# A change to a kernel

A Trainium2 kernel in raw Bass. Each change is traced through the code before it is run; then its result is given, and at the end why.

## The inputs

The reference program's inputs, by name, type and shape:

~~~text
L0_attn_x: float32 [2, 4096, 256]
L0_attn_time_mix_k: float32 [256]
L0_attn_time_mix_v: float32 [256]
L0_attn_time_mix_r: float32 [256]
L0_attn_W_k: float32 [256, 256]
L0_attn_W_v: float32 [256, 256]
L0_attn_W_r: float32 [256, 256]
L0_attn_W_o: float32 [256, 256]
L0_attn_time_decay: float32 [256]
L0_attn_time_first: float32 [256]
L0_ffn_w1_w: float32 [1024, 256]
L0_ffn_w1_s: float32 [1024]
L0_ffn_w2_w: float32 [1024, 256]
L0_ffn_w2_s: float32 [1024]
L0_ffn_h1_w: float32 [1024, 1024]
L0_ffn_h1_s: float32 [1024]
L0_ffn_h2_w: float32 [1024, 1024]
L0_ffn_h2_s: float32 [1024]
L0_ffn_w3_w: float32 [256, 1024]
L0_ffn_w3_s: float32 [256]
~~~

## The kernel

This version passes the check below. Parts that the changes do not touch are left out, as marked.

~~~python
import itertools
from contextlib import ExitStack
import numpy as np
from concourse import mybir
F32 = mybir.dt.float32
F32R = mybir.dt.float32r
BF16 = mybir.dt.bfloat16
U16 = mybir.dt.uint16
I32 = mybir.dt.int32
ALU = mybir.AluOpType
ACT = mybir.ActivationFunctionType
AX_X = mybir.AxisListType.X
P = 128
# ... lines 14 to 21 left out
class Tally:
    def __init__(self, ctx, nc, name, per, unit=1, ahead=1, like=None):
        self.sem = like.sem if like else ctx.enter_context(nc.semaphore(name))
        self.per, self.unit, self.ahead = per, unit, ahead
    def start(self, eng):
        eng.sem_inc(self.sem, self.per * self.unit)
    def at(self, tile, k=None):
        k = self.per if k is None else k
        return tile * (self.per * self.unit) + (self.ahead * self.per + k) * self.unit
    def add(self, instruction):
        instruction.then_inc(self.sem, self.unit)
        return instruction
class Chain:
    def __init__(self, ctx, nc, name, per=0):
        self.sem = ctx.enter_context(nc.semaphore(name))
# ... lines 37 to 45 left out
class Mixing:
    def __init__(self, ctx, nc, chunks, seqs, halves, seg, banks, tok, dve_chain, pool_chain, ahead, seqs_ahead, like=None):
# ... lines 48 to 56 left out
        def by_seq(name, per, same):
            return Tally(ctx, nc, name, per, 1, seqs_ahead, same)
        self.pe_xT = by_chunk("pe_xT", chunks, like and like.pe_xT)
        self.pe_kvr = by_chunk("pe_kvr", 3 * chunks, like and like.pe_kvr)
# ... lines 61 to 63 left out
        self.act_kvr = by_chunk("act_kvr", 3 * chunks, like and like.act_kvr)
        self.act_exp = by_chunk("act_exp", 5, like and like.act_exp)
        self.act_x2 = by_chunk("act_x2", chunks, like and like.act_x2)
        self.act_seed = by_seq("act_seed", n_seqs, like and like.act_seed)
        self.act_x1 = by_seq("act_x1", n_seqs, like and like.act_x1)
        self.act_norm1 = by_seq("act_norm1", blocks, like and like.act_norm1)
        self.act_norm2 = by_seq("act_norm2", blocks, like and like.act_norm2)
        self.dve_mix = by_chunk("dve_mix", 3 * chunks, like and like.dve_mix)
# ... lines 72 to 77 left out
def build(nc, x, vectors, w_mix, w_ffn, s3, out):
    n_seq, T, D = x.shape
    DC = D // P
    H = 1024
    HC = H // P
    TILE = 512
    SEG = TILE // n_seq
    HALVES = SEG // P
    NB = TILE // P
    NT = T // SEG
# ... lines 88 to 90 left out
    HALF = Q // 2
    QC = HC // 2
# ... lines 93 to 99 left out
    with ExitStack() as ctx:
        def sb(name, shape, dt=F32):
            return ctx.enter_context(nc.sbuf_tensor(name, shape, dt))
        def overlay(name, shape, dt):
            with nc.sbuf_tensor(name, shape, dt) as t:
                return t
        def tally(name, per, unit=1, ahead=1):
            return Tally(ctx, nc, name, per, unit, ahead)
        NW = 2 * W12 + W3
        CHECKS = (4, 2, 1 + 8, 2 * 4)
        CHECK_AT = (0, 4, 6, 15)
        DONE = (4, 6, 17, 23)
        w_rnd = sb("w_rnd", [P, NW], F32R)
# ... lines 113 to 118 stand in the diff
        mix_k = sb("mix_k", [P, DC, TILE])
        mix_v = sb("mix_v", [P, DC, TILE])
        mix_r = sb("mix_r", [P, DC, TILE])
        x2_hi = overlay("x2_hi", [P, DC, TILE], F32R)
        k_sb = sb("k_sb", [P, DC, TILE])
        x2_lo = overlay("x2_lo", [P, DC, TILE], F32R)
        r_sb = sb("r_sb", [P, DC, TILE])
        v_sb = sb("v_sb", [P, DC, TILE])
        x1_next = sb("x1_next", [P, NB, D])
        fresh = sb("fresh", [P, DC, TILE])
        early = overlay("early", [P, 2, NB * D], F32)
        parts = sb("parts", [P, 2, QC, SEG])
        stage2 = overlay("stage2", [P, 4 * Q], F32)
        blocks8 = sb("blocks8", [P, 8, QC, SEG])
        stage1 = overlay("stage1", [P, 7 * Q], F32)
        op_hi = sb("op_hi", [P, STEPS, QC, SEG], F32R)
        op_lo = sb("op_lo", [P, STEPS, QC, SEG], F32R)
        norm_first = early[:, 0, :]
        unused = early[:, 1, :].bitcast(BF16)
        vec = sb("vec", [P, vectors.shape[1]])
        s3_row = sb("s3_row", [P, D])
        ident = sb("ident", [P, P])
        carry_x = sb("carry_x", [P, DC, n_seq, 1])
        carry_p = sb("carry_p", [P, DC, n_seq, 1])
        carry_q = sb("carry_q", [P, DC, n_seq, 1])
        stats = sb("stats", [P, NB, 6])
        moments = sb("moments", [P, NB, 2])
        var_eps = sb("var_eps", [P, NB])
        minus_half = sb("minus_half", [P, NB])
        mean_neg = sb("mean_neg", [P, NB])
        rstd = sb("rstd", [P, NB])
        offset = sb("offset", [P, NB])
        zeros = sb("zeros", [P, NB])
        low_sums = sb("low_sums", [P, sum(CHECKS)])
        low_max = sb("low_max", [1, len(CHECKS)])
        ones = sb("ones", [P, 1])
        general = sb("general", [1, len(CHECKS)], I32)
        warm_act = sb("warm_act", [P, NB])
        acc0, acc1, acc2 = (ctx.enter_context(nc.psum_tensor(f"acc{i}", [P, 1024], F32)) for i in range(3))
        att = ctx.enter_context(nc.psum_tensor("att", [P, 1024], F32))
        BANK = [t[:, 512 * h:512 * (h + 1)] for t in (acc0, acc1, acc2, att) for h in range(2)]
        PAIRS = [(BANK[a], BANK[a + 1]) for a in (0, 4, 6, 2, 0, 4, 2, 4)]
# ... lines 161 to 172 left out
        def operands(t):
            return LAST_OPERANDS if isinstance(t, int) and t == NT - 1 else OPERANDS
        PLAIN_STEPS = 2 * 2 * 4
        PLAIN_WEIGHTS = (A11, A12, A21, A22)
        PLAIN_OPERANDS = ((B11, T1), (B21, B22))
        PLAIN_BANKS = [((acc2, att), (acc0, acc1)), ((acc2, acc0), (acc2, acc0))]
        GATE_BANKS = [[BANK[b] for b in order] for order in ((4, 5, 6, 7, 2, 3, 1, 6), (0, 1, 4, 5, 2, 3, 4, 5))]
        FIRST_BANKS = ([BANK[b] for b in (6, 7, 4, 5)], BANK[0:4])
# ... lines 181 to 186 stand in the diff
        def flat(slot):
            return slot.rearrange("p c o -> p (c o)").bitcast(F32)
        scratch = nc.dram_tensor("scratch", [2, STEPS + 1, 2, P, HALF], F32, kind="Internal").ap()
        w_plain = nc.dram_tensor("w_plain", [P, W3], F32, kind="Internal").ap()
        tmk, tmv, tmr, decay, first = (vec[:, DC * j:DC * (j + 1)] for j in range(5))
        s1, s2, sh1, sh2 = (vec[:, 5 * DC + HC * j:5 * DC + HC * (j + 1)] for j in range(4))
        norm_ch = norm[:].rearrange("p (c t) -> p c t", c=DC)
        out_tok = mix_v[:].rearrange("p c t -> p (c t)").rearrange("p (b d) -> p b d", b=NB)
        def by_seq(ap):
            return ap.rearrange("p c (n t) -> p c n t", n=n_seq)
        def by_block(ap):
            return ap.rearrange("p (b d) -> p b d", b=NB)
        now, before = seq[:, :, :, 1:], seq[:, :, :, 0:SEG]
# ... lines 200 to 206 left out
        ld_vec, ld_wm = (ctx.enter_context(nc.semaphore(n)) for n in ("ld_vec", "ld_wm"))
        ld_first = [ctx.enter_context(nc.semaphore(f"ld_first{n}")) for n in range(n_seq)]
        ld_w, through_w3, ld_s3 = (ctx.enter_context(nc.semaphore(n)) for n in ("ld_w", "through_w3", "ld_s3"))
        ld_raw = [[ctx.enter_context(nc.semaphore(f"ld_raw{l + 1}_{k}")) for k in range(4)] for l in range(2)]
        ld_eighth = [ctx.enter_context(nc.semaphore(f"ld_eighth{l + 1}")) for l in range(2)]
        sums = [ctx.enter_context(nc.semaphore(f"sums{l + 1}")) for l in range(2)]
        st_block = [[ctx.enter_context(nc.semaphore(f"st_block{l + 1}_{k}")) for k in range(4)] for l in range(2)]
        st_sum = [[ctx.enter_context(nc.semaphore(f"st_sum{l + 1}_{k}")) for k in range(4)] for l in range(2)]
        setup_pool = ctx.enter_context(nc.semaphore("setup_pool"))
        setup_dve = ctx.enter_context(nc.semaphore("setup_dve"))
        setup_ident = ctx.enter_context(nc.semaphore("setup_ident"))
        spare = ctx.enter_context(nc.semaphore("spare"))
        flag_sum = ctx.enter_context(nc.semaphore("flag_sum"))
        flag_set = ctx.enter_context(nc.semaphore("flag_set"))
        low_done = ctx.enter_context(nc.semaphore("low_done"))
        ld_stage = ctx.enter_context(nc.semaphore("ld_stage"))
# ... lines 223 to 226 left out
        AREA = [part_of(stage2, 4 * HALF), part_of(stage2, 6 * HALF), part_of(stage1, 4 * HALF), part_of(stage1, 11 * HALF)]
        S3_, S1_, S2_, S4_ = AREA
        STAGE = [part_of(stage2, 0), part_of(stage2, 2 * HALF)]
        FIRST_BLOCKS = (A11_, A12_, A21_, A22_)
        first_chains = Chain(ctx, nc, "first_dve_chain"), Chain(ctx, nc, "first_pool_chain")
        FIRST = [Mixing(ctx, nc, DC, range(1), HALVES, SEG, FIRST_BANKS[0], by_block(norm_first), *first_chains, ahead=0, seqs_ahead=0)]
        FIRST.append(Mixing(ctx, nc, DC, range(1, 2), HALVES, SEG, FIRST_BANKS[1], by_block(norm_first), *first_chains, ahead=1, seqs_ahead=1,
                            like=FIRST[0]))
        WHOLE = Mixing(ctx, nc, DC, range(n_seq), HALVES, SEG, [BANK[b] for b in (6, 7, 6, 7)], by_block(norm[:]),
                       Chain(ctx, nc, "dve_chain", 36), Chain(ctx, nc, "pool_chain", 4), ahead=1, seqs_ahead=0, like=FIRST[0])
        pe_a, pe_b, pe_half, pe_w3 = (tally(n, k) for n, k in (("pe_a", HC), ("pe_b", HC), ("pe_half", HALF_STEPS), ("pe_w3", 2)))
        act_silu, act_hi01, act_hi23, act_hi45, act_hi6 = (tally(n, k) for n, k in (
            ("act_silu", HC), ("act_hi01", 2), ("act_hi23", 2), ("act_hi45", 2), ("act_hi6", 1)))
        dve_prod, dve_t1, dve_t23, dve_t4, dve_lo01, dve_lo23, dve_lo45, dve_lo6 = (tally(n, k) for n, k in (
            ("dve_prod", HC), ("dve_t1", 2), ("dve_t23", 2), ("dve_t4", 1), ("dve_lo01", 2), ("dve_lo23", 2), ("dve_lo45", 2), ("dve_lo6", 1)))
        act_p1, act_p5, act_u2 = (tally(n, 2) for n in ("act_p1", "act_p5", "act_u2"))
        dve_c12, dve_c22 = tally("dve_c12", 2), tally("dve_c22", 2)
        act_g11, act_g12, act_g22, act_g21 = (tally(n, 2 * QC) for n in ("act_g11", "act_g12", "act_g22", "act_g21"))
        dve_t1b, dve_t23b, dve_t4b = (tally(n, 1) for n in ("dve_t1b", "dve_t23b", "dve_t4b"))
        act_hiB11, act_hiT1, act_hiT23, act_hiB22, act_hiB21, act_hiT4 = (tally(f"act_hi{n}", 1) for n in (
            "B11", "T1", "T23", "B22", "B21", "T4"))
        dve_loB11, dve_loT1, dve_loT23, dve_loB22, dve_loB21, dve_loT4 = (tally(f"dve_lo{n}", 1) for n in (
            "B11", "T1", "T23", "B22", "B21", "T4"))
        act_hiG11, act_hiG12, act_hiG22, act_hiG21 = (tally(f"act_hiG{n}", 1) for n in (11, 12, 22, 21))
        dve_loG11, dve_loG12, dve_loG22, dve_loG21 = (tally(f"dve_loG{n}", 1) for n in (11, 12, 22, 21))
# ... lines 252 to 257 stand in the diff
        st_x1 = tally("st_x1", n_seq, 16)
        dve_last, st_last, pe_block = (ctx.enter_context(nc.semaphore(n)) for n in ("dve_last", "st_last", "pe_block"))
        first_scan = ctx.enter_context(nc.semaphore("first_scan"))
        first_wo = ctx.enter_context(nc.semaphore("first_wo"))
        first_x1 = ctx.enter_context(nc.semaphore("first_x1"))
        first_num = ctx.enter_context(nc.semaphore("first_num"))
        first_y = ctx.enter_context(nc.semaphore("first_y"))
        first_var = ctx.enter_context(nc.semaphore("first_var"))
        first_rstd = ctx.enter_context(nc.semaphore("first_rstd"))
        first_gate, first_silu, first_prod = (tally(n, HC, ahead=0) for n in ("first_gate", "first_silu", "first_prod"))
        pool_hi = tally("pool_hi", 8, ahead=0)
        first_hi, first_lo, first_rows = (tally(n, 4, ahead=0) for n in ("first_hi", "first_lo", "first_rows"))
        GATE, SILU, PROD = (first_gate, pe_b), (first_silu, act_silu), (first_prod, dve_prod)
        block = ctx.enter_context(nc.Block())
        @block.sync
        def _(sp):
            st_x1.start(sp)
# ... lines 275 to 282 left out
            def keep_x1(t, parts=None):
                sp.wait_ge(WHOLE.act_x1.sem, WHOLE.act_x1.at(t))
                stand_alone(sp, spare, t)
                for n in range(n_seq):
                    st_x1.add(sp.dma_start(out_tiles[n, t], x1_next[:, HALVES * n:HALVES * (n + 1), :]))
# ... lines 288 to 290 left out
            def fill(n, src):
                ld_ring[n % SLOTS].add(sp.dma_start(ring[:, n % SLOTS, :, :].rearrange("p c o -> p (c o)").bitcast(F32), src))
# ... lines 293 to 295 left out
            def load_plain(l, n):
                if l == 0:
                    block = FIRST_BLOCKS[n // 2]
                    src = AREA[block][:, HALF * (n % 2):HALF * (n % 2 + 1)]
                    sp.wait_ge(ld_raw[0][block], 16)
                else:
                    src = scratch[1, PLAIN_WEIGHTS[n // 2], n % 2]
                    sp.wait_ge(st_block[1][n // 2], 16)
                if n < SLOTS:
                    fill(n, src)
                else:
                    sp.dma_start(flat(eighth[l]), src).then_inc(ld_eighth[l], 16)
# ... lines 308 to 319 left out
            def to_scratch(l, step, src, stored):
                sp.dma_start(scratch[l, step].rearrange("h p f -> p h f"), src.rearrange("p (h f) -> p h f", h=2)).then_inc(stored, 16)
# ... lines 322 to 326 left out
            def keep_blocks(l, parts):
                for k in parts:
                    if l == 0:
                        sp.wait_ge(ld_raw[0][FIRST_BLOCKS[k]], 16)
                    src = AREA[FIRST_BLOCKS[k]] if l == 0 else raw_block(1, FIRST_BLOCKS[k])
                    to_scratch(l, PLAIN_WEIGHTS[k], src, st_block[l][k])
            def store_sum(l, k):
                step, src = ((S1, S1_), (S3, S3_), (S2, S2_), (S4, S4_))[k]
# ... lines 335 to 339 left out
            sp.dma_start(wm[:], w_mix).then_inc(ld_wm, 16)
# ... lines 341 to 403 left out
        def _(pe):
            for t in (pe_a, pe_b, pe_half, pe_w3):
                t.start(pe)
            def keep_warm(n, moving, bank=BANK[3]):
# ... lines 408 to 412 left out
            def transpose_x(s, t):
                pe.wait_ge(s.act_norm1.sem, s.act_norm1.at(t))
                for c in range(DC):
                    for b in s.blocks:
                        mm = transposed(s, s.banks[c], b, c)
                    s.pe_xT.add(mm)
            def project(s, t, chunks=range(3 * DC)):
                for j in chunks:
                    which, e = divmod(j, DC)
                    src = (mix_k, mix_v, mix_r)[which]
                    pe.wait_ge(s.dve_mix.sem, s.dve_mix.at(t, (which + 1) * DC))
                    if s is WHOLE and j >= 2:
                        pe.wait_ge(s.act_kvr.sem, s.act_kvr.at(t, j - 1))
                    elif j >= 4:
                        pe.wait_ge(s.act_kvr.sem, s.act_kvr.at(t, j - 3))
                    for c in range(DC):
# ... lines 429 to 434 stand in the diff
                    for c in range(DC):
                        if c == 0:
                            pe.wait_ge(first_y, 1 + FIRST.index(s))
                        else:
                            pe.wait_ge(s.dve_y.sem, s.dve_y.at(t))
                        for b, bank in zip(s.blocks, WO_BANKS[FIRST.index(s)]):
                            mm = pe.matmul(bank[:, s.cols], v_sb[:, c, b * P:(b + 1) * P], wm[:, 3, c, :], start=False, stop=(c == DC - 1),
                                           skip_group_check=True)
                            if c == DC - 1 and b == s.blocks[0]:
                                mm.then_inc(first_wo, 1)
                    s.pe_wo.add(mm)
                    return
                pe.wait_ge(s.dve_y.sem, s.dve_y.at(t))
                for b in s.blocks:
                    for c in range(DC):
                        mm = pe.matmul(s.banks[b // 2][:, (b % 2) * D:(b % 2 + 1) * D], v_sb[:, c, b * P:(b + 1) * P],
                                       wm[:, 3, c, :], start=False, stop=(c == DC - 1), skip_group_check=True)
                    if b % 2:
                        s.pe_wo.add(mm)
            def transpose_x2(s, t):
                pe.wait_ge(s.act_x1.sem, s.act_x1.at(t))
                if s is not WHOLE:
                    for k, b in enumerate(s.blocks):
                        pe.wait_ge(s.act_norm2.sem, s.act_norm2.at(t, k + 1))
                        for c in range(DC):
                            mm = transposed(s, s.banks[2 + c], b, c)
                            if k:
                                s.pe_x2T.add(mm)
                    return
                pe.wait_ge(s.act_norm2.sem, s.act_norm2.at(t))
                for c in range(DC):
                    for b in s.blocks:
                        mm = transposed(s, s.banks[2 + c], b, c)
                    s.pe_x2T.add(mm)
            def mlp(exact, part):
# ... lines 470 to 472 left out
                def gate(i, chunks=range(HC)):
                    pe.wait_ge(WHOLE.dve_x2.sem, WHOLE.dve_x2.at(i))
                    for m, j in itertools.product(chunks, range(2)):
# ... lines 476 to 484 left out
                        for c in range(DC):
                            pe.matmul(bank[:], w[:, c, m * P:(m + 1) * P], act(x2_hi[:, c, :]), start=(c == 0), stop=False)
                            mm = pe.matmul(bank[:], w[:, c, m * P:(m + 1) * P], act(x2_lo[:, c, :]), start=False, stop=(c == DC - 1))
                        done.add(mm)
                def step(i, l, s, halves=(0, 1)):
                    k = operands(i)[l][s]
                    begins = k in (B11, T1)
                    bank = {B11: X[l], T1: Z, B21: Y[l], T2: X[l], B22: Z, T3: X[l], T4: X[l]}[k]
                    for h in halves:
                        n = 2 * STEPS * l + 2 * s + h
                        pe.wait_ge(ld_ring[n % SLOTS].sem, ld_ring[n % SLOTS].at(i, n // SLOTS + 1))
                        if l == 0 and k == T4:
                            pe.wait_ge(dve_lo6.sem, dve_lo6.at(i))
                        elif l == 0:
                            rest = {B11: dve_lo01, T1: dve_lo01, B21: dve_lo23, B22: dve_lo23, T2: dve_lo45, T3: dve_lo45}[k]
                            pe.wait_ge(rest.sem, rest.at(i, h + 1))
                        else:
                            rest = {B11: dve_loB11, T1: dve_loT1, B21: dve_loB21, B22: dve_loB22, T2: dve_loT23, T3: dve_loT23, T4: dve_loT4}[k]
                            pe.wait_ge(rest.sem, rest.at(i))
                        if h == 0:
                            free(i, l, k)
                        for c in (2 * h, 2 * h + 1):
                            for m in range(QC):
                                w = ring[:, n % SLOTS, c % 2, m * P:(m + 1) * P]
                                out = bank[:, m * SEG:(m + 1) * SEG]
                                pe.matmul(out, act(w), act(op_hi[:, k, c, :]), start=(begins and c == 0 and m % 2 == 0), stop=False,
                                          skip_group_check=True)
                                mm = pe.matmul(out, act(w), act(op_lo[:, k, c, :]), start=False, stop=(c == QC - 1), skip_group_check=True)
                        pe_half.add(mm)
# ... lines 514 to 528 left out
                def accumulate(b, k, chunks, start, bank=None):
                    bank = Z[:, b * D:(b + 1) * D] if bank is None else bank
                    for c in range(QC):
                        at = (b % 2) * P
                        pe.matmul(bank, act(op_hi[:, k, c, at:at + P]), w3[:, chunks + c, :], start=(start and c == 0), stop=False,
                                  skip_group_check=True)
                        mm = pe.matmul(bank, act(op_lo[:, k, c, at:at + P]), w3[:, chunks + c, :], start=False,
# ... lines 536 to 580 left out
                def gate_first(n, chunks=range(HC)):
                    s = FIRST[n]
                    pe.wait_ge(s.dve_x2.sem, s.dve_x2.at(0))
                    for m in chunks:
# ... lines 585 to 587 left out
                        if n == 0 and m in (4, 5):
                            pe.wait_ge(FIRST[1].act_kvr.sem, FIRST[1].act_kvr.at(0, m + 1))
# ... lines 590 to 595 left out
                        for j, w in enumerate((w1, w2)):
                            out = bank[:, j * SEG:(j + 1) * SEG]
                            for c in range(DC):
                                pe.matmul(out, w[:, c, m * P:(m + 1) * P], act(x2_hi[:, c, s.cols]), start=(j == 0 and c == 0), stop=False,
                                          skip_group_check=True)
                                mm = pe.matmul(out, w[:, c, m * P:(m + 1) * P], act(x2_lo[:, c, s.cols]), start=False, stop=(c == DC - 1),
                                               skip_group_check=True)
                        GATE[n].add(mm)
                def plain(l, s, block, halves=(0, 1)):
# ... lines 605 to 607 left out
                    for h in halves:
# ... lines 609 to 621 left out
                        for c in (2 * h, 2 * h + 1):
                            for m in range(QC):
                                w = PLAIN_SLOTS[l][n][:, c % 2, m * P:(m + 1) * P]
                                out = bank[:, m * SEG:(m + 1) * SEG]
                                pe.matmul(out, act(w), act(op_hi[:, k, c, :]), start=(block % 2 == 0 and c == 0 and m % 2 == 0), stop=False,
                                          skip_group_check=True)
                                mm = pe.matmul(out, act(w), act(op_lo[:, k, c, :]), start=False, stop=(block % 2 == 1 and c == QC - 1),
                                               skip_group_check=True)
                        if s == 1:
                            pe_half.add(mm)
                    if s == 0 and block % 2 == 1 and 1 in halves:
                        first_rows.add(mm)
# ... lines 634 to 649 left out
                if part == 1:
# ... lines 651 to 660 left out
                    project(WHOLE, 1, [0, 1])
                    plain(0, 1, 2)
                    plain(0, 1, 3)
                    project(WHOLE, 1, [2, 3])
                    sum_flags(2)
                    project(WHOLE, 1, [4, 5])
                    return
                if part == 2:
                    for block in range(4):
                        plain(1, 0, block)
                    plain(1, 1, 0)
                    plain(1, 1, 1)
                    project_out(WHOLE, 1)
                    plain(1, 1, 2)
                    plain(1, 1, 3)
                    first_last()
# ... lines 677 to 682 stand in the diff
                    transpose_x(WHOLE, i + 1)
                    gate(i, [HC - 1])
# ... lines 685 to 702 stand in the diff
                    step(i, 1, 5, [0])
                    project_out(WHOLE, i + 1)
                    step(i, 1, 5, [1])
                    step(i, 1, 6)
                    last(i, lambda: transpose_x2(WHOLE, i + 1))
                i = NT - 1
                gate(i)
                for l in range(2):
                    for s in range(STEPS):
                        step(i, l, s)
# ... lines 713 to 718 left out
            w_k = wm[:, 0, :, :].rearrange("p c d -> p (c d)")
            keep_warm(WARM[1], w_k)
            project(early_seq, 0)
            transpose_x(late_seq, 0)
            pe.wait_ge(early_seq.act_kvr.sem, early_seq.act_kvr.at(0))
            keep_warm(WARM[2], w_k)
            project_out(early_seq, 0)
            project(late_seq, 0, range(2 * DC - 1))
# ... lines 727 to 731 left out
            project(late_seq, 0, range(2 * DC - 1, 3 * DC))
# ... lines 733 to 760 left out
        def _(act):
# ... lines 762 to 764 left out
            def normalise(s, src, done):
                for b in s.blocks:
                    done.add(act.activation(s.tok[:, b, :], src[:, b, :], ACT.Identity, bias=offset[:, b:b + 1], scale=rstd[:, b:b + 1]))
            def ln1(s, t):
                if s is WHOLE:
# ... lines 770 to 773 left out
            def ln2(s, t):
                if s is WHOLE:
# ... lines 776 to 779 left out
                normalise(s, x1_next, s.act_norm2)
            def copy_x(s, t):
                if s is WHOLE:
                    act.wait_ge(s.pool_num.sem, s.pool_num.at(t - 1))
                    act.wait_ge(s.act_x.sem, s.act_x.at(t - 1))
                s.act_x.add(act.activation(seq[:, :, s.seqs, 0:1], carry_x[:, :, s.seqs], ACT.Copy))
                for c in range(DC):
                    act.wait_ge(s.pe_xT.sem, s.pe_xT.at(t, c + 1))
                    s.act_x.add(act.activation(now[:, c, s.seqs], s.banks[c][:].rearrange("p (n t) -> p n t", n=n_seq)[:, s.seqs], ACT.Copy))
                act.wait_ge(s.act_x.sem, s.act_x.at(t, 3))
                s.act_x.add(act.activation(carry_x[:, :, s.seqs], seq[:, :, s.seqs, SEG:SEG + 1], ACT.Copy))
            def copy_kvr(s, t, chunks=range(3 * DC)):
                for j in chunks:
                    which, e = divmod(j, DC)
                    act.wait_ge(s.pe_kvr.sem, s.pe_kvr.at(t, j + 1))
                    if s is not WHOLE and which == 0:
                        act.wait_ge(first_scan, DC * FIRST.index(s) + e + 1)
                    s.act_kvr.add(act.activation((k_sb, v_sb, r_sb)[which][:, e, s.cols], s.banks[KVR_BANK[j]][:, s.cols], ACT.Copy))
            def exp(s, t, k):
                act.wait_ge(s.dve_pre.sem, s.dve_pre.at(t, (1, 2, 3, 4)[k] if isinstance(t, int) and t < 2 else (3, 4, 1, 2)[k]))
                ap, sign = ((fresh, -1.0), (norm_ch, 1.0), (mix_v, 1.0), (mix_k, -1.0))[k]
                s.act_exp.add(act.activation(ap[:, :, s.cols], ap[:, :, s.cols], ACT.Exp, scale=sign))
# ... lines 802 to 808 stand in the diff
                if s is not WHOLE:
                    for b, bank in zip(s.blocks, WO_BANKS[FIRST.index(s)]):
                        seeded = act.activation(bank[:, s.cols], x_in[:, b, :], ACT.Copy)
                    s.act_seed.add(seeded)
                    return
                for j in s.pairs:
                    s.act_seed.add(act.activation(s.banks[j][:].rearrange("p (b d) -> p b d", b=2), x_in[:, 2 * j:2 * j + 2, :], ACT.Copy))
            def copy_x1(s, t):
                if s is WHOLE:
                    act.wait_ge(st_x1.sem, st_x1.at(t - 1))
                if s is not WHOLE:
                    first_bank, second_bank = WO_BANKS[FIRST.index(s)]
                    act.wait_ge(first_wo, 1 + FIRST.index(s))
                    act.activation(x1_next[:, s.blocks[0], :], first_bank[:, s.cols], ACT.Copy).then_inc(first_x1, 1)
                    act.wait_ge(s.pe_wo.sem, s.pe_wo.at(t))
                    s.act_x1.add(act.activation(x1_next[:, s.blocks[1], :], second_bank[:, s.cols], ACT.Copy))
                    return
                for k, j in enumerate(s.pairs):
                    act.wait_ge(s.pe_wo.sem, s.pe_wo.at(t, k + 1))
                    s.act_x1.add(act.activation(x1_next[:, 2 * j:2 * j + 2, :], s.banks[j][:].rearrange("p (b d) -> p b d", b=2), ACT.Copy))
            def round_x2(s, t):
                for c in range(DC):
                    act.wait_ge(s.pe_x2T.sem, s.pe_x2T.at(t, c + 1))
                    s.act_x2.add(act.activation(x2_hi[:, c, s.cols], s.banks[2 + c][:, s.cols], ACT.Copy))
            def silu(i, m):
# ... lines 834 to 836 left out
                act_silu.add(act.activation(fresh[:, m % 2, :], PAIRS[m][0], ACT.Silu, scale=s1[:, m:m + 1]))
            def hi(ks, chunks, done, src=None):
                src = ks if src is None else src
                done.add(act.activation(op_hi[:, ks, chunks, :], blocks8[:, src, chunks, :], ACT.Copy))
# ... lines 841 to 853 left out
            def part(i, l, k, src, dst, done):
                act.wait_ge(pe_half.sem, pe_half.at(i, 2 * STEPS * l + 2 * (operands(i)[l].index(k) + 1)))
                done.add(act.activation(parts[:, dst, :, :], src[:].rearrange("p (m t) -> p m t", m=QC), ACT.Copy))
# ... lines 857 to 926 left out
            def gelu_plain(l, row, s):
                done = ((act_g11, act_g12), (act_g21, act_g22))[row][s]
                src, block = PLAIN_BANKS[l][s][row], PLAIN_OPERANDS[row][s]
# ... lines 930 to 936 left out
            def check_piece(at, src, sem, value):
# ... lines 938 to 1023 left out
            copy_kvr(WHOLE, 1, [0, 1])
# ... lines 1025 to 1027 left out
            copy_kvr(WHOLE, 1, [2])
            gelu_plain(0, 1, 1)
            copy_kvr(WHOLE, 1, [3])
            for k in range(4):
                exp(WHOLE, 1, k)
            copy_kvr(WHOLE, 1, [4, 5])
            exp_r(WHOLE, 1)
# ... lines 1035 to 1052 left out
            with act.Fori(1, NT - 1) as i:
# ... lines 1054 to 1067 left out
                hi45(i, 1)
                copy_kvr(WHOLE, i + 1, [0])
                hi23(i, 1)
                p1(i, 0)
                copy_kvr(WHOLE, i + 1, [1])
                copy_kvr(WHOLE, i + 1, [2])
# ... lines 1074 to 1097 stand in the diff
                g12(i, 1)
                hiG12(i)
                hiT4(i)
                g22(i, 1)
                hiG22(i)
                copy_x1(WHOLE, i + 1)
# ... lines 1104 to 1150 left out
        def _(dve):
# ... lines 1152 to 1176 left out
            def mix_difference(s, t):
                dve.wait_ge(s.act_x.sem, s.act_x.at(t, 1 + DC))
                link(s, dve.tensor_tensor(by_seq(norm_ch)[:, :, s.seqs], now[:, :, s.seqs], before[:, :, s.seqs], ALU.subtract))
                settle(s, t)
            def mix(s, t, which):
                dst, tm = ((mix_k, tmk), (mix_v, tmv), (mix_r, tmr))[which]
                if s is WHOLE and dst is mix_v:
                    dve.wait_ge(sp_stored.sem, sp_stored.at(t - 2))
                if s is WHOLE and dst is mix_r:
                    dve.wait_ge(pe_b.sem, pe_b.at(t - 1))
                for c in range(DC):
                    s.dve_mix.add(dve.scalar_tensor_tensor(
                        by_seq(dst[:])[:, c, s.seqs], by_seq(norm_ch)[:, c, s.seqs], tm[:, c:c + 1], before[:, c, s.seqs],
                        ALU.mult, ALU.add))
            def running_max(s, t, c):
                if c == 0:
                    dve.wait_ge(s.act_kvr.sem, s.act_kvr.at(t, DC))
                    dve.wait_ge(s.dve_mix.sem, s.dve_mix.at(t))
                    link(s, dve.tensor_copy(seq[:, :, s.seqs, 0:1], carry_p[:, :, s.seqs]))
                    settle(s, t)
                for n in s.pairs:
                    link(s, dve.tensor_tensor_scan(
                        now[:, c, n, :], decay[:, c:c + 1].broadcast_to([P, SEG]), by_seq(k_sb[:])[:, c, n, :],
                        carry_p[:, c, n, :], ALU.add, ALU.max))
                if c == DC - 1:
                    settle(s, t)
                    link(s, dve.tensor_copy(carry_p[:, :, s.seqs], seq[:, :, s.seqs, SEG:SEG + 1]))
            def first_running_max(s):
                dve.wait_ge(s.dve_mix.sem, s.dve_mix.at(0))
# ... lines 1206 to 1208 left out
                n = s.pairs[0]
                for c in range(DC):
                    dve.wait_ge(s.pe_kvr.sem, s.pe_kvr.at(0, c + 1))
                    dve.tensor_tensor_scan(
                        now[:, c, n, :], decay[:, c:c + 1].broadcast_to([P, SEG]), s.banks[KVR_BANK[c]][:, s.cols],
# ... lines 1214 to 1219 stand in the diff
                for c in range(DC):
                    link(s, dve.scalar_tensor_tensor(by_seq(mix_k[:])[:, c, s.seqs], k4[:, c], first[:, c:c + 1], p4[:, c], ALU.add, ALU.subtract))
            def next_exponents(s, t):
                k4, p4 = by_seq(k_sb[:])[:, :, s.seqs], before[:, :, s.seqs]
                for c in range(DC):
                    if s is not WHOLE:
                        dve.wait_ge(s.act_kvr.sem, s.act_kvr.at(t, c + 1))
                    link(s, dve.scalar_tensor_tensor(by_seq(norm_ch)[:, c, s.seqs], p4[:, c], decay[:, c:c + 1], k4[:, c], ALU.add, ALU.subtract))
# ... lines 1228 to 1231 left out
            def now_clamps(s, t, k):
                e = mix_k[:, :, s.cols]
                dve.wait_ge(s.pe_kvr.sem, s.pe_kvr.at(t, 2 * DC))
# ... lines 1235 to 1237 left out
            def next_clamps(s, t, k):
                g = norm_ch[:, :, s.cols]
                if s is WHOLE:
# ... lines 1241 to 1247 left out
            def first_exponents(s, t):
                next_exponents(s, t)
                settle(s, t)
                next_clamps(s, t, 0)
                now_exponents(s, t)
                settle(s, t)
# ... lines 1254 to 1259 stand in the diff
                link(s, dve.tensor_tensor(new, new, v_sb[:, :, s.cols], ALU.mult))
            def recurrence(s, t, c):
                if c == 0:
                    settle(s, t)
                    link(s, dve.tensor_copy(seq[:, :, s.seqs, 0:1], carry_q[:, :, s.seqs]))
                for n in s.pairs:
                    link(s, dve.tensor_tensor_scan(
                        now[:, c, n, :], by_seq(norm_ch)[:, c, n, :], by_seq(fresh[:])[:, c, n, :],
                        carry_q[:, c, n, :], ALU.mult, ALU.add))
                if c == DC - 1:
                    settle(s, t)
                    s.dve_q.add(dve.tensor_copy(carry_q[:, :, s.seqs], seq[:, :, s.seqs, SEG:SEG + 1]))
            def denominator(s, t):
                dve.wait_ge(s.act_exp.sem, s.act_exp.at(t, 5 if s is FIRST[1] else 4))
                k_ = k_sb[:, :, s.cols]
                link(s, dve.scalar_tensor_tensor(k_, mix_k[:, :, s.cols], WKV_EPS, mix_v[:, :, s.cols], ALU.add, ALU.add))
# ... lines 1276 to 1281 stand in the diff
            def invert(s, t, chunks=range(DC)):
                for c in chunks:
                    link(s, dve.reciprocal(k_sb[:, c, s.cols], r_sb[:, c, s.cols]))
            def weigh_first(s, c):
                if c == 0:
                    dve.wait_ge(first_num, 1 + FIRST.index(s))
                else:
                    dve.wait_ge(s.pool_num.sem, s.pool_num.at(0))
                    if s is FIRST[0]:
# ... lines 1291 to 1301 left out
            def ln2_statistics(s, t):
                if s is not WHOLE:
                    dve.wait_ge(first_x1, 1 + FIRST.index(s))
                    settle(s, t)
                    link(s, dve.bn_stats(stats[:, s.blocks[0], :], x1_next[:, s.blocks[0], :]))
                    dve.wait_ge(s.act_x1.sem, s.act_x1.at(t))
                    link(s, dve.bn_stats(stats[:, s.blocks[1], :], x1_next[:, s.blocks[1], :]))
# ... lines 1309 to 1313 left out
                statistics(s, t, x1_next)
            def rest_x2(s, t):
                for c in range(DC):
                    dve.wait_ge(s.act_x2.sem, s.act_x2.at(t, c + 1))
                    s.dve_x2.add(dve.tensor_tensor(x2_lo[:, c, s.cols], s.banks[2 + c][:, s.cols], x2_hi[:, c, s.cols].bitcast(F32),
                                                   ALU.subtract))
# ... lines 1320 to 1323 left out
            def prod(i, m):
                dve.wait_ge(act_silu.sem, act_silu.at(i, m + 1))
                dve.wait_ge(pe_b.sem, pe_b.at(i, m + 1))
                dst = blocks8[:, B11::B12 - B11, m, :] if m < QC else blocks8[:, B21:B22 + 1, m - QC, :]
                dve_prod.add(dve.scalar_tensor_tensor(dst, by_half(PAIRS[m][1]), s2[:, m:m + 1], by_half(fresh[:, m % 2, :]),
                                                      ALU.mult, ALU.mult))
            def difference(dst, a, b, chunks):
                return dve.tensor_tensor(blocks8[:, dst, chunks, :], blocks8[:, a, chunks, :], blocks8[:, b, chunks, :], ALU.subtract)
# ... lines 1332 to 1335 left out
            def lo(ks, chunks, done, src=None):
                src = ks if src is None else src
# ... lines 1338 to 1431 left out
            def combine(l, k, dst, a, b, op):
                if k:
                    dve.wait_ge(sums[l], k)
                dve.tensor_tensor(dst, a, b, op).then_inc(sums[l], 1)
            def block_sum(l, k):
# ... lines 1437 to 1448 left out
                dst, a, b, op = ((S1_, a21, a22, ALU.add), (S3_, a11, a21, ALU.subtract), (S2_, S1_, a11, ALU.subtract), (S4_, a12, S2_, ALU.subtract))[k]
# ... lines 1450 to 1455 left out
            def finish_last():
# ... lines 1457 to 1462 left out
                dve.tensor_tensor(pair, pair, x1_next[:, 2:4, :], ALU.add).then_inc(dve_last, 1)
                for b, bank in enumerate((LAST_BLOCK, Z[:, D:2 * D])):
# ... lines 1465 to 1467 left out
                    dve.tensor_tensor(out_tok[:, b, :], out_tok[:, b, :], x1_next[:, b, :], ALU.add).then_inc(dve_last, 1)
# ... lines 1469 to 1587 left out
            with dve.Fori(1, NT - 1) as i:
# ... lines 1589 to 1612 left out
                lo45(i, 1)
                lo23(i, 1)
                t4(i)
                running_max(WHOLE, t, 0)
                running_max(WHOLE, t, 1)
                exponents(WHOLE, t)
# ... lines 1619 to 1633 stand in the diff
                gated_denominator(WHOLE, t)
                invert(WHOLE, t)
                c12(i, 1)
                weigh(WHOLE, t)
                t4b(i)
                c22(i, 1)
# ... lines 1640 to 1690 left out
        def _(pool):
# ... lines 1692 to 1705 left out
            def numerator(s, t):
                if s is not FIRST[1]:
                    pool.wait_ge(s.dve_den.sem, s.dve_den.at(t))
                pool.wait_ge(s.act_exp.sem, s.act_exp.at(t, 5 if s is FIRST[1] else 4))
                pool.wait_ge(s.dve_q.sem, s.dve_q.at(t))
                for cs in ([slice(0, DC)] if s is WHOLE else [slice(c, c + 1) for c in range(DC)]):
                    v_, old_q = v_sb[:, cs, s.cols], by_seq(norm_ch)[:, cs, s.seqs]
                    s.pool_chain.link(pool.tensor_tensor(v_, mix_v[:, cs, s.cols], v_, ALU.mult))
                    weighed = pool.tensor_tensor(old_q, by_seq(mix_k[:])[:, cs, s.seqs], before[:, cs, s.seqs], ALU.mult)
                    if s is FIRST[0] and cs.stop == DC:
# ... lines 1716 to 1733 left out
            def add_out(i, order=(1, 0)):
                pool.wait_ge(st_x1.sem, st_x1.at(i))
# ... lines 1736 to 1748 left out
            pool.memset(carry_p[:], LOWEST).then_inc(setup_pool, 1)
            pool.wait_ge(setup_pool, 2)
            for k, s in enumerate(FIRST):
                first_deviation(s, 1 + k)
            for k, s in enumerate(FIRST):
# ... lines 1754 to 1759 stand in the diff
            hi_plain(0, 0, 1)
            hi_plain(0, 1, 1)
            numerator(WHOLE, 1)
            hi_plain(1, 0, 0)
            hi_plain(1, 1, 0)
# ... lines 1765 to 1805 left out
~~~

## The check

Each version is built for the chip and then run in the instruction-level simulator with its race detector on. The run must end, and the outputs must be finite and agree with the reference within bounds. A version can fail by a data race, a semaphore race, a deadlock, NaN or inf, wrong values, a read of memory that it has not written, or a refusal by the build. The simulator fills memory that was never written with NaN and refuses most reads of bytes that still belong to an earlier tile.

## Change 1, to the kernel above

~~~diff
--- before.py
+++ after.py
@@ -113,6 +113,7 @@
         w_raw = w_rnd[:].bitcast(F32)
         ring = sb("ring", [P, SLOTS, 2, 512], F32R)
         wm = sb("wm", [P, 4, DC, D])
+        wr_sums = sb("wr_sums", [P, 4, P])
         x_in = sb("x_in", [P, NB, D])
         norm = sb("norm", [P, NB * D])
         seq = sb("seq", [P, DC, n_seq, SEG + 1])
@@ -181,6 +182,13 @@
         WO_BANKS = [[BANK[b] for b in pair] for pair in ((6, 7), (3, 1))]
         FLAG_BANK = [BANK[b] for b in (7, 0, 4, 4)]
         LAST_BLOCK = BANK[6][:, 0:D]
+        wr11, wr12, wr21, wr22 = (wm[:, 2, c, e * P:(e + 1) * P] for e in range(2) for c in range(2))
+        wr_s1, wr_s2, wr_s3, wr_s4 = (wr_sums[:, k, :] for k in range(4))
+        r11, r12, r21, r22 = (mix_r[:, c, n * SEG:(n + 1) * SEG] for c in range(2) for n in range(2))
+        r_t1, r_t2, r_t3, r_t4 = (x1_next[:, k, :] for k in range(4))
+        r_p5, r_u2 = r_t1, r_t2
+        R_X, R_Z, R_Y = BANK[6][:, 0:SEG], BANK[7][:, 0:SEG], BANK[7][:, SEG:2 * SEG]
+        r_out = [[r_sb[:, e, n * SEG:(n + 1) * SEG] for n in range(2)] for e in range(2)]
         PAIR_OF, ALL = (slice(0, 2), slice(2, 4)), slice(0, QC)
         eighth = [t[:, T4, :, :].rearrange("p c t -> p (c t)").rearrange("p (c o) -> p c o", c=2) for t in (op_hi, op_lo)]
         PLAIN_SLOTS = [[ring[:, k, :, :] for k in range(SLOTS)] + [eighth[l]] for l in range(2)]
@@ -252,6 +260,8 @@
         dve_fin = tally("dve_fin", 2)
         dve_var, pool_rstd = tally("dve_var", 4), tally("pool_rstd", 2)
         ld_ring = [tally(f"ld_ring{k}", USES, 16) for k in range(SLOTS)]
+        pe_r, act_r, dve_r, dve_tr = (tally(n, k, ahead=0) for n, k in (("pe_r", 4), ("act_r", 3), ("dve_r", 2), ("dve_tr", 4)))
+        sum_r = ctx.enter_context(nc.semaphore("sum_r"))
         ld_x = tally("ld_x", n_seq, 16)
         st_out = tally("st_out", n_seq, 16, ahead=0)
         sp_stored = tally("sp_stored", 1)
@@ -429,6 +439,31 @@
                         mm = pe.matmul(s.banks[KVR_BANK[j]][:, s.cols], wm[:, which, c, e * P:(e + 1) * P], src[:, c, s.cols],
                                        start=(c == 0), stop=(c == DC - 1))
                     s.pe_kvr.add(mm)
+            def r_matmul(out, w, x, start, stop):
+                return pe.matmul(out, w, x, start=start, stop=stop, skip_group_check=True)
+            def r_point(t, k):
+                u = t - 2
+                if k == 0:
+                    pe.wait_ge(WHOLE.dve_mix.sem, WHOLE.dve_mix.at(t))
+                    pe.wait_ge(WHOLE.act_kvr.sem, WHOLE.act_kvr.at(t, 2 * DC))
+                    pe.wait_ge(dve_tr.sem, dve_tr.at(u, 1))
+                    r_matmul(R_Z, wr_s1, r_t1, True, False)
+                    pe_r.add(r_matmul(R_Y, wr11, r11, False, False))
+                if k == 1:
+                    pe.wait_ge(act_r.sem, act_r.at(u, 2))
+                    pe.wait_ge(dve_tr.sem, dve_tr.at(u, 3))
+                    WHOLE.pe_kvr.add(r_matmul(R_X, wr_s2, r_t2, False, False))
+                    mm = r_matmul(R_Y, wr12, r21, False, True)
+                    pe_r.add(mm)
+                if k == 2:
+                    pe.wait_ge(act_r.sem, act_r.at(u, 3))
+                    pe.wait_ge(WHOLE.act_kvr.sem, WHOLE.act_kvr.at(t, 2 * DC + 1))
+                    WHOLE.pe_kvr.add(r_matmul(R_X, wr_s3, r_t3, False, False))
+                    pe_r.add(r_matmul(R_Z, wr_s4, r22, False, True))
+                if k == 3:
+                    pe.wait_ge(dve_r.sem, dve_r.at(u, 1))
+                    pe.wait_ge(dve_tr.sem, dve_tr.at(u, 4))
+                    pe_r.add(r_matmul(R_X, wr22, r_t4, False, True))
             def project_out(s, t):
                 pe.wait_ge(s.act_seed.sem, s.act_seed.at(t))
                 if s is not WHOLE:
@@ -677,6 +712,7 @@
                     return
                 pe.sem_inc(pe_a.sem, HC)
                 pe.sem_inc(pe_half.sem, HALF_STEPS - PLAIN_STEPS)
+                pe.wait_ge(sum_r, 4)
                 with pe.Fori(1, NT - 1) as i:
                     gate(i, range(HC - 1))
                     pe.wait_ge(dve_prod.sem, dve_prod.at(i, 3))
@@ -685,18 +721,20 @@
                     step(i, 0, 0)
                     step(i, 0, 1)
                     project(WHOLE, i + 1, [0, 1, 2])
-                    step(i, 0, 2, [0])
-                    step(i, 0, 2, [1])
-                    project(WHOLE, i + 1, [3])
+                    step(i, 0, 2)
                     step(i, 0, 3)
                     step(i, 0, 4)
                     step(i, 0, 5)
-                    project(WHOLE, i + 1, [4])
-                    step(i, 0, 6)
+                    project(WHOLE, i + 1, [3])
+                    step(i, 0, 6, [0])
+                    r_point(i + 1, 0)
+                    step(i, 0, 6, [1])
                     step(i, 1, 0, [0])
-                    project(WHOLE, i + 1, [5])
+                    r_point(i + 1, 1)
                     step(i, 1, 0, [1])
+                    r_point(i + 1, 2)
                     step(i, 1, 1)
+                    r_point(i + 1, 3)
                     step(i, 1, 2)
                     step(i, 1, 3)
                     step(i, 1, 4)
@@ -802,7 +840,24 @@
             def exp_r(s, t):
                 act.wait_ge(s.act_kvr.sem, s.act_kvr.at(t))
                 s.act_exp.add(act.activation(r_sb[:, :, s.cols], r_sb[:, :, s.cols], ACT.Exp, scale=-1.0))
+            def r_copy(t, k):
+                act.wait_ge(pe_r.sem, pe_r.at(t - 2, (1, 1, 2)[k]))
+                dst, src = ((R_X, R_Y), (r_p5, R_Z), (r_u2, R_X))[k]
+                act_r.add(act.activation(dst, src, ACT.Copy))
+            def r_exp(t, k):
+                if k == 0:
+                    act.wait_ge(pe_r.sem, pe_r.at(t - 2, 2))
+                    WHOLE.act_kvr.add(act.activation(r_out[0][0], R_Y, ACT.Exp, scale=-1.0))
+                if k == 1:
+                    act.wait_ge(pe_r.sem, pe_r.at(t - 2, 4))
+                    WHOLE.act_kvr.add(act.activation(r_out[1][0], R_X, ACT.Exp, scale=-1.0))
+                if k == 2:
+                    act.wait_ge(dve_r.sem, dve_r.at(t - 2))
+                    late_half = by_seq(r_sb[:])[:, :, 1, :]
+                    WHOLE.act_exp.add(act.activation(late_half, late_half, ACT.Exp, scale=-1.0))
             def seed_x(s, t):
+                if s is WHOLE and not isinstance(t, int):
+                    act.wait_ge(dve_r.sem, dve_r.at(t - 2))
                 act.wait_ge(s.act_kvr.sem, s.act_kvr.at(t))
                 if s is FIRST[1]:
                     act.wait_ge(PROD[0].sem, PROD[0].at(0, 7))
@@ -1074,24 +1129,27 @@
                 g11(i, 0)
                 hiB11(i)
                 p5(i, 0)
-                copy_kvr(WHOLE, i + 1, [3])
                 hi6(i)
                 u2(i, 0)
                 exp(WHOLE, i + 1, 0)
                 exp(WHOLE, i + 1, 1)
                 exp(WHOLE, i + 1, 2)
                 g12(i, 0)
+                copy_kvr(WHOLE, i + 1, [3])
                 g22(i, 0)
                 hiB22(i)
                 hiT1(i)
-                copy_kvr(WHOLE, i + 1, [4])
+                r_copy(i + 1, 0)
+                r_copy(i + 1, 1)
                 g21(i, 0)
+                exp(WHOLE, i + 1, 3)
+                r_copy(i + 1, 2)
+                r_exp(i + 1, 0)
                 hiT23(i)
-                exp(WHOLE, i + 1, 3)
                 p1(i, 1)
                 hiB21(i)
-                copy_kvr(WHOLE, i + 1, [5])
-                exp_r(WHOLE, i + 1)
+                r_exp(i + 1, 1)
+                r_exp(i + 1, 2)
                 p5(i, 1)
                 seed_x(WHOLE, i + 1)
                 u2(i, 1)
@@ -1214,6 +1272,20 @@
                         carry_p[:, c, n, :], ALU.add, ALU.max).then_inc(first_scan, 1)
                 dve.wait_ge(first_scan, DC * (FIRST.index(s) + 1))
                 link(s, dve.tensor_copy(carry_p[:, :, s.seqs], seq[:, :, s.seqs, SEG:SEG + 1]))
+            def r_difference(t, k):
+                if k == 0:
+                    dve.wait_ge(WHOLE.dve_mix.sem, WHOLE.dve_mix.at(t))
+                    dve.wait_ge(st_x1.sem, st_x1.at(t - 1))
+                if k == 2:
+                    dve.wait_ge(dve_tr.sem, dve_tr.at(t - 2, 1))
+                if k == 3:
+                    dve.wait_ge(dve_tr.sem, dve_tr.at(t - 2, 3))
+                dst, a, b = ((r_t1, r12, r11), (r_t3, r22, r12), (r_t2, r22, r_t1), (r_t4, r21, r_t2))[k]
+                dve_tr.add(dve.tensor_tensor(dst, a, b, ALU.subtract))
+            def r_sum(t, k):
+                dve.wait_ge(pe_r.sem, pe_r.at(t - 2, 3))
+                dst, a, b = ((r_out[1][1], R_X, r_p5), (r_out[0][1], R_Z, r_u2))[k]
+                dve_r.add(dve.tensor_tensor(dst, a, b, ALU.add))
             def now_exponents(s, t):
                 k4, p4 = by_seq(k_sb[:])[:, :, s.seqs], before[:, :, s.seqs]
                 dve.wait_ge(s.pe_kvr.sem, s.pe_kvr.at(t, DC))
@@ -1254,6 +1326,8 @@
                 now_clamps(s, t, 2)
             def gain(s, t):
                 dve.wait_ge(s.act_exp.sem, s.act_exp.at(t, 2))
+                if s is WHOLE:
+                    dve.wait_ge(s.act_kvr.sem, s.act_kvr.at(t, 2 * DC))
                 if s is FIRST[0]:
                     dve.wait_ge(s.act_kvr.sem, s.act_kvr.at(t, 2 * DC))
                 new = fresh[:, :, s.cols]
@@ -1276,6 +1350,8 @@
             def gated_denominator(s, t):
                 k_, r_ = k_sb[:, :, s.cols], r_sb[:, :, s.cols]
                 dve.wait_ge(s.act_exp.sem, s.act_exp.at(t))
+                if s is WHOLE:
+                    dve.wait_ge(s.act_kvr.sem, s.act_kvr.at(t))
                 settle(s, t)
                 s.dve_den.add(dve.scalar_tensor_tensor(r_, r_, 1.0, k_, ALU.add, ALU.mult))
                 dve.wait_ge(s.dve_den.sem, s.dve_den.at(t))
@@ -1619,15 +1695,21 @@
                 clamps(WHOLE, t)
                 lo6(i)
                 loB11(i)
+                r_difference(t, 0)
+                r_difference(t, 1)
                 c12(i, 0)
-                gain(WHOLE, t)
+                r_difference(t, 2)
+                r_difference(t, 3)
                 c22(i, 0)
                 t1b(i)
+                gain(WHOLE, t)
                 recurrence(WHOLE, t, 0)
                 t23b(i)
                 loT1(i)
                 recurrence(WHOLE, t, 1)
                 loB22(i)
+                r_sum(t, 0)
+                r_sum(t, 1)
                 loT23(i)
                 denominator(WHOLE, t)
                 loB21(i)
@@ -1754,6 +1836,14 @@
                 numerator(s, 0)
                 first_deviation(s, 3 + k)
             pool.sem_inc(WHOLE.pool_chain.sem, WHOLE.pool_chain.per)
+            def r_weights(k, dst, a, b, subtract):
+                if k:
+                    pool.wait_ge(sum_r, k)
+                pool.tensor_tensor(dst, a, b, ALU.subtract if subtract else ALU.add).then_inc(sum_r, 1)
+            r_weights(0, wr_s1, wr21, wr22, False)
+            r_weights(1, wr_s2, wr_s1, wr11, True)
+            r_weights(2, wr_s3, wr11, wr21, True)
+            r_weights(3, wr_s4, wr12, wr_s2, True)
             tile_deviation(1, 1)
             hi_plain(0, 0, 0)
             hi_plain(0, 1, 0)
~~~

### Trace

1. Hunks in diff order.
 - `wr_sums` [P,4,P] F32, 2048 bytes per partition.
 - Names: `wr11..wr22` (slices of `wm`), `wr_s1..4`, `r11..r22` (`mix_r`), `r_t1..4` (`x1_next`), `r_p5`/`r_u2` on `r_t1`/`r_t2`, `R_X` in BANK[6], `R_Z` and `R_Y` in BANK[7], `r_out` in `r_sb`.
 - Tallies `pe_r` 4, `act_r` 3, `dve_r` 2, `dve_tr` 4, and `sum_r`.
 - PE: `r_point` 0 to 3, a wait on `sum_r`, and a loop in which `project` 3 moves behind step (0,5) while `project` 4 and 5 go.
 - ACT: `r_copy`, `r_exp`, an extra wait in `seed_x`, loop order.
 - DVE: `r_difference`, `r_sum`, extra waits in `gain` and `gated_denominator`, loop order.
 - Pool: `r_weights`.

2. Space. The eight plain halves are `SLOTS` plus one `eighth`, so SLOTS is 7; T1..T4 and four B blocks less one give STEPS 7. D = 256 and SEG = 256. Bytes: w_rnd 24576, ring 28672, wm 8192, wr_sums 2048, x_in 4096, norm 4096, seq 4112, mix 12288, k/r/v 12288, x1_next 4096, fresh 4096, parts 8192, blocks8 32768, op_hi and op_lo 57344, vec 168 (if 42 columns), s3_row 1024, ident 512, small ones about 420. The sum is about 208990. The Trainium skill's SBUF page gives about 208 KiB usable, 212992. About 4000 bytes remain.

3. Algebra. `wr` enumerates e outer and c inner, so wr12 is (e0,c1); r12 is (c0, second sequence). S1=A21+A22, S2=S1-A11, S3=A11-A21, S4=A12-S2. T1=r12-r11, T3=r22-r12, T2=r22-T1, T4=r21-T2.
 - Z=S1T1=P5. Y=A11r11, then +A12r21, giving C11.
 - X is seeded with P1; +S2T2 gives U2 (kept in `r_u2`); +S3T3 gives U3; `r_sum` 0 adds P5, which is C22.
 - Z+S4r22, plus U2, is C12 by `r_sum` 1. X+A22T4 is U3+A22(r21-T2), which is C21.
 Destinations `r_out[1][1]`, `[0][1]`, `[0][0]`, `[1][0]` match. The late half gets its exponent in `r_exp` 2. All in F32.

4. Written bits. Does start=False on X accumulate on the ACT seed? `project` 2 wrote all 512 columns of bank 6 with start on c==0, so its bits are set; the PSUM page says ACT writes leave them alone, so S2T2 adds to P1. In bank 7, the start of R_Z clears the bank, then R_Y with start False overwrites. After k0 columns 0:256 and 256:512 are both set, so the later `project_out` over the `seed_x` data also accumulates.

5. Counts for i=1: t=2, u=0. `pe_r` reaches 1,2,3,4 over k0..k3, and 4 more each trip (i=2 waits from 5). `act_r` gets 3, `dve_r` 2, `dve_tr` 4. `pe_kvr` gets 4 from `project` and 2 from k1, k2: 6. `act_kvr` gets 4 copies and `r_exp` 0 and 1: 6. `act_exp` gets four exps and `r_exp` 2: 5. At the last trip i=NT-2, u=NT-3, the same totals hold.

6. Bank conflicts. k0 writes bank 7 after `act_kvr.at(t, 2 * DC)`, that is after copy 3. k1 writes banks 6 and 7 after `act_r` 2, so both copies have read bank 7. `r_copy` 2 and `r_exp` 0 read after `pe_r` 2; k2 waits for `act_r` 3 and `act_kvr` 5, which are those two. `r_sum` 0 reads bank 6 after `pe_r` 3; k3 waits `dve_r` 1. `r_sum` 1 reads bank 7 while k3 and `r_exp` 1 use only bank 6. `seed_x` waits for `dve_r` 2 and `act_kvr` 6 before rewriting either. Clean.

7. Does `r_copy` 1 overwrite `r_t1` while `r_difference` 2 still reads it? Its own wait, `pe_r` 1, implies `dve_tr` 1. On ACT, though, `g22(i,0)` and `hiT1(i)` come before it, and on DVE `c22(i, 0)` and `t1b(i)` come after `r_difference` 3. `hiT1` needs the T1 that `t1b` makes. Its wait line is left out, but the passing code needs that edge. `r_difference` 3 also waits on `dve_tr` 3. The same edge covers `r_copy` 2 over `r_t2` against `r_difference` 3, since VectorE is strict FIFO by the Trainium skill's TensorE page. The suspicion falls by that edge.

8. `x1_next` as scratch. The store of tile i: `st_x1.at(t - 1)` in k==0. ACT `normalise` of tile i: its completion feeds transpose_x2, round_x2 and rest_x2, and DVE waited for `act_x2` earlier. Before `copy_x1(t)` refills it, PE reads of T3 and T4 precede `project_out`, hence `pe_wo`; DVE reads of `r_p5` and `r_u2` precede `dve_r`, awaited in `seed_x`. `r_sum` reads ACT's `r_p5` and `r_u2` after `pe_r` 3, which followed `act_r` 3.

9. `r_sb` shares bytes with `x2_lo`. The first new write is `r_exp` 0 after `pe_r` 2, and PE finished `gate(i)` before that. `mix_r` is rewritten only after `pe_b.at(t - 1)`, the next gate, behind every `r_point`.

10. Weights: Pool reads `wm` after `numerator(FIRST[1])`, whose `dve_q`/`act_exp` waits lead back to `project`, so the load has landed. `r_weights` 1 waits for 1 and reads S1; 3 waits for 3 and reads S2. PE waits for `sum_r` 4 before the loop.

11. Cycles. DVE `clamps` waits `pe_kvr` 4, now behind step (0,5). Steps 0 to 5 need lo01, lo23, lo45, all issued on DVE earlier; only T4, which needs `lo6`, must be step 6, as X takes T4 after `c22` has read it. T3 needs `u2`, on ACT before the exps. So `project` 3 finishes, clamps run, exps 0 to 2 run, `c12` and `g12` run, copy 3 runs, then `gain` (behind `c22` and `t1b`) gets its 4. r_point 0 follows.
 `r_copy` 0,1 need only r_point 0. r_point 1 needs those and `dve_tr` 3. `g21` needs step (0,6), ahead of r_point 1. r_point 2 needs `r_exp` 0, behind exp 3, whose exponents precede. `r_sum` needs r_point 2, before step (1,1). Z must begin with T1, so B22 cannot be step (1,1), and `p5(i,1)`, behind `r_exp` 1, is not needed there. No cycle appears.
 Where SP issues `keep_x1` in the loop is left out; DVE now needs that store earlier than `copy_x1` did. Nothing printed makes it late.

12. Moved reads: `gain` reads `v_sb` after the added `act_kvr` 4; Pool reads it after exp 3, behind copy 3. `gated_denominator` waits for all 6 and all 5. For t=1, copies 0 to 5 and `exp_r` supply the same counts, and `seed_x` skips `dve_r` since t is an int.

13. Operands: DVE takes one PSUM input per `r_sum`, Pool touches only SBUF, matmul shapes are [128,128] by [128,256], both F32.

14. Forecast: a pass. The riskiest access is `r_copy` 1 over `r_t1`, closed by DVE's order and the `t1b` to `hiT1` edge. The residue is the unseen place of `keep_x1` and that unseen wait.

Verdict before the run: it passes the check (chance of passing: 80 in 100).

### Result

The version passed the check. It also gave the right result on a Trainium2 chip.

## Why change 1 passed

A near version deadlocked:

~~~text
DeadlockException: Deadlock detected!
simulate(): machine quiescent with 17 timeline(s) still parked — deadlock:
  Core 0: ACT waits for PE, PE waits for ACT.
  The program has branches, so an instruction said to be still to come may never run.
  Core 0: ACT is stuck at I-11269 (Activation, kernel.py:835): pe_kvr (Sem146) is 24 and must be >= 25. PE I-1687 (Matmult, kernel.py:439) adds 1 on each pass of its loop, and PE is stuck in that loop at I-1697; 31 more instructions would add to it.
[cut]
~~~

From that version to this one:

~~~diff
--- before.py
+++ after.py
@@ -453,5 +453,5 @@
                     pe.wait_ge(act_r.sem, act_r.at(u, 2))
                     pe.wait_ge(dve_tr.sem, dve_tr.at(u, 3))
-                    r_matmul(R_X, wr_s2, r_t2, False, False)
+                    WHOLE.pe_kvr.add(r_matmul(R_X, wr_s2, r_t2, False, False))
                     mm = r_matmul(R_Y, wr12, r21, False, True)
                     pe_r.add(mm)
@@ -459,5 +459,5 @@
                     pe.wait_ge(act_r.sem, act_r.at(u, 3))
                     pe.wait_ge(WHOLE.act_kvr.sem, WHOLE.act_kvr.at(t, 2 * DC + 1))
-                    r_matmul(R_X, wr_s3, r_t3, False, False)
+                    WHOLE.pe_kvr.add(r_matmul(R_X, wr_s3, r_t3, False, False))
                     pe_r.add(r_matmul(R_Z, wr_s4, r22, False, True))
                 if k == 3:
~~~

The place most easily broken was the count on `pe_kvr`. That tally is built as `by_chunk("pe_kvr", 3 * chunks, ...)`, so each tile must add 6. The change drops `project` of chunks 4 and 5 from the loop, which leaves four increments from `project(WHOLE, i + 1, [0, 1, 2])` and `project(WHOLE, i + 1, [3])`. The two lines that restore the total are `WHOLE.pe_kvr.add(r_matmul(R_X, wr_s2, r_t2, False, False))` and `WHOLE.pe_kvr.add(r_matmul(R_X, wr_s3, r_t3, False, False))`.

The near version lacks both `add` calls. Each loop trip then adds 4 while `copy_kvr` waits for `s.pe_kvr.at(t, j + 1)`, which rises by 6 per tile. The message fits: ACT is parked with `pe_kvr` at 24 where 25 is needed, and PE is in its loop, waiting for ACT. Which trip that is cannot be fixed from the message's printed part alone; the second loop trip is likely, since the first still finds its four chunks.

The rule comes from the code (`Tally.at`), and the message confirms it. The data hand-offs rest mainly on `pe_r`, `act_r`, `dve_tr`, `dve_r` and `act_kvr`; `r_point` waits for the last four before its own rewrites of banks 6 and 7. The version passed the check and was right on the chip.

The trace in hindsight. Step 5 decided it: "`pe_kvr` gets 4 from `project` and 2 from k1, k2: 6", the exact count the near version misses. The recounts of `pe_r` 4, `act_r` 3, `dve_r` 2, `dve_tr` 4, `act_kvr` 6 and `act_exp` 5 hold. Step 14 named another access, `r_copy` 1 over `r_t1`, as riskiest; step 7 closes it by the left-out wait of `hiT1`. Steps 2 (constants of the left-out lines), 9, 10 and 11 (`gate`, the `ld_wm` wait, the place of `keep_x1`) also lean on lines left out. The pass settles for the simulator the doubts over `keep_x1`, the `r_t1` reuse and space; the chip's right result shows no harm in that run.

To carry over. When a change removes instructions that add to a per-tile tally, recount the increments per loop trip against the tally's `per`, and find which new instruction supplies each missing one.
